# A change to a kernel

A Trainium2 kernel in raw Bass for eight cores. Each change is traced through the code before it is run; then its result is given, and at the end why.

## The inputs

From the reference program:

~~~python
kernel_name = 'mk_recurrent_d1_jaxref_1024_9c03bb'
def setup_inputs(seed: int = 0):
    np.random.seed(seed)
    _w = jnp.asarray
    def _L0_attn_setup():
        import jax, jax.numpy as jnp
        import numpy as np
        EMBED_DIM = 1024
        NUM_HEADS = 16
        HEAD_DIM = EMBED_DIM // NUM_HEADS
        BATCH = 2
        SEQ = 2048
        key = jax.random.key(seed)
        ks = jax.random.split(key, 9)
        f16 = jnp.float16
        def w(k):
            return (jax.random.normal(k, (EMBED_DIM, EMBED_DIM), dtype=jnp.float32) * 0.02).astype(f16)
        def b(k):
            return (jax.random.normal(k, (EMBED_DIM,), dtype=jnp.float32) * 0.02).astype(f16)
        hidden = (jax.random.normal(ks[0], (BATCH, SEQ, EMBED_DIM), dtype=jnp.float32) * 0.5).astype(f16)
        return {'hidden_states': hidden, 'wq': w(ks[1]), 'bq': b(ks[2]), 'wk': w(ks[3]), 'bk': b(ks[4]), 'wv': w(ks[5]), 'bv': b(ks[6]), 'wo': w(ks[7]), 'bo': b(ks[8])}
    _L0_attn_in = _L0_attn_setup()
    def _L0_ffn_setup():
        import jax, jax.numpy as jnp
        import numpy as np
        R = 64
        key = jax.random.key(seed)
        k1, k2, k3 = jax.random.split(key, 3)
        B, S, D_IN, D_OUT = (8, 4096, 1024, 1024)
        x = jax.random.normal(k1, (B, S, D_IN), dtype=jnp.float32)
        weight = jax.random.normal(k2, (D_OUT, D_IN), dtype=jnp.float32) * (1.0 / np.sqrt(D_IN))
        disha = jax.random.normal(k3, (R, D_OUT), dtype=jnp.float32) * 0.01
        return {'x': x, 'weight': weight, 'disha': disha}
    _L0_ffn_in = _L0_ffn_setup()
    _d = {
        "L0_attn_hidden_states": _L0_attn_in["hidden_states"],
        "L0_attn_wq": _L0_attn_in["wq"],
        "L0_attn_bq": _L0_attn_in["bq"],
        "L0_attn_wk": _L0_attn_in["wk"],
        "L0_attn_bk": _L0_attn_in["bk"],
        "L0_attn_wv": _L0_attn_in["wv"],
        "L0_attn_bv": _L0_attn_in["bv"],
        "L0_attn_wo": _L0_attn_in["wo"],
        "L0_attn_bo": _L0_attn_in["bo"],
        "L0_ffn_weight": _L0_ffn_in["weight"],
        "L0_ffn_disha": _L0_ffn_in["disha"],
    }
    _x0 = _d["L0_attn_hidden_states"]
    _d["L0_attn_hidden_states"] = jax.random.normal(jax.random.fold_in(jax.random.key(seed), 1), (8, 2048, 1024), dtype=_x0.dtype)
    del _x0
    return _d
~~~

## The kernel

This version passes the check below.

~~~python
import numpy as np
import concourse.bass as bass
import concourse.mybir as mybir
from concourse.bass_utils import run_bass_kernel_spmd
from contextlib import ExitStack
F32 = mybir.dt.float32
F16 = mybir.dt.float16
AF = mybir.ActivationFunctionType
ALU = mybir.AluOpType
T, E, H, D = 2048, 1024, 16, 64
NP = 128
NTT = T // NP
ECH = E // NP
NTC = 4
NPAIR = H // 2
MM_US = 0.2155
EXP_SET = "natural_log_exp_and_others"
def batches():
    out, u = [], 0
    for tc in range(NTC):
        for p in range(NPAIR):
            for sc in range(0, 4 * tc + 4, 2):
                out.append((tc, p, [(u + i, sc + i, max(0, sc + i - 4 * tc) * NP) for i in range(2)]))
                u += 2
    return out
def fillers(tc):
    n = 4 * tc
    K = [[("K", t, p), ("Q", t, p)] for t in (tc, tc + 1) for p in range(NPAIR)]
    v0, v1 = ([("V", tt, h) for tt in range(n, n + 4)] for h in range(2))
    if tc == 3:
        o = [("O", tt, h) for tt in range(12) for h in range(2)]
        return [K[2] + K[3], K[4] + K[5], K[6] + K[7] + v1[:1], v1[1:3], v1[3:] + o[:3], o[3:10], o[10:17], o[17:]]
    q = [K[1] if tc == 0 else v0, K[2] + v1[:1], K[3] + v1[1:2], K[4] + v1[2:], K[5], K[6], K[7], K[8] + K[9]]
    if tc == 2:
        v3 = [("V", tt, 0) for tt in range(12, 16)]
        q = q[:5] + [q[5] + v3[:1], q[6] + v3[1:3], v3[3:] + q[7]]
    for i in range(4):
        q[i].append(("LN", n + 4 + i))
        q[i + 1].append(("T", n + 4 + i))
    for i in range(16):
        if i // 2 == 4 * tc + (i // 2) % 4:
            q[(4 if tc == 0 else 0) + i // 2 % 4].append(("WEFF", i))
    return q
GATES = {(1, 5): (0, 1), (1, 6): (2, 3), (1, 7): (4, 5), (2, 2): (6, 7), (2, 7): (8, 9), (3, 0): (10, 11),
         (3, 2): (12, 13), (3, 3): (14, 15)}
WEIGHT = {"T": 2, "LN": 0, "WEFF": 0}
def weight(w):
    return WEIGHT.get(w[0], ECH)
def schedule():
    order, due, tiles = [], [], []
    now = [0.0]
    burst = [False]
    bs = batches()
    def later(us, *token):
        due.append((now[0] + us, len(due), token))
    def advance(us):
        now[0] += us
        for d in sorted(x for x in due if x[0] <= now[0]):
            if not (burst[0] and d[2][0] in ("LNR", "LNA", "XL")):
                due.remove(d)
                order.append(d[2])
    def tile(kind, *which):
        n = len(tiles)
        tiles.append((kind,) + which)
        return n
    def evict(n):
        kind = tiles[n][0]
        order.append(("EV", n) + tiles[n])
        if kind == "Q" and tiles[n][1] * 8 + tiles[n][2] + 3 < 32:
            order.append(("WQK", tiles[n][1] * 8 + tiles[n][2] + 3))
        if kind == "V" and tiles[n][1:] == (NTT - 1, 1):
            order.append(("BO",))
        if kind == "O":
            tt, h = tiles[n][1:]
            wait = max([0.0] + [x[0] - now[0] for x in due if x[2][0] == "NRM"])
            later(wait, "OM", n, tt, h)
            later(wait + 2.2, "ST", tt, h)
            if h == 1 and tt + 2 < 12:
                later(wait + 2.2, "XR", tt + 2)
            if (tt, h) == (3, 1):
                order.append(("XF",))
    def whole(kind, *which):
        n = tile(kind, *which)
        if kind == "T":
            order.append(("T", n) + which)
            advance(0.6)
        else:
            order.append(("MM", n, 0, ECH))
            advance(ECH * MM_US)
        evict(n)
    def ln(tt):
        order.append(("LNS", tt))
        later(2.5, "LNR", tt)
        later(4.0, "LNA", tt)
        if tt + 2 < NTT:
            later(5.5, "XL", tt + 2)
    order += [("LNS", 0), ("LNR", 0), ("LNA", 0), ("LNS", 1), ("LNR", 1), ("LNS", 2), ("LNR", 2)]
    for tt in range(4):
        whole("T", tt)
        if tt < 3:
            order.append(("LNA", tt + 1))
        if tt == 0:
            order += [("LNS", 3), ("LNR", 3)]
        if tt > 0:
            whole("V", tt - 1, 0)
    whole("V", 3, 0)
    order += [("XL", 4), ("XL", 5), ("WL", 0), ("WL", 1)]
    whole("K", 0, 0)
    whole("Q", 0, 0)
    cur = [None, 0]
    def fill(q, count):
        done = 0
        while done < count and (q or cur[0] is not None):
            if cur[0] is None:
                w = q.pop(0)
                if w[0] == "LN":
                    ln(w[1])
                    continue
                if w[0] == "WEFF":
                    order.append(w)
                    if w[1] + 2 < 2 * ECH:
                        order.append(("WL", w[1] + 2))
                    continue
                if w[0] == "T":
                    for d in sorted(x for x in due if x[2][0] in ("LNR", "LNA") and x[2][1] == w[1]):
                        due.remove(d)
                        order.append(d[2])
                    whole(*w)
                    done += 2
                    continue
                cur[0], cur[1] = tile(*w), 0
            n, a = cur
            b = min(ECH, a + count - done)
            order.append(("MM", n, a, b))
            advance((b - a) * MM_US)
            done += b - a
            cur[1] = b
            if b == ECH:
                evict(n)
                cur[0] = None
        return done
    def gate(tts):
        done = fill([], ECH)
        order.append(("SILU",))
        burst[0] = True
        for tt in tts:
            for h in range(2):
                whole("G", tt, h)
        burst[0] = False
        order.append(("EXP",))
        if tts == (14, 15):
            order.append(("WO",))
        return done
    def needed(q, want):
        done = 0
        while any(w in q for w in want) or (cur[0] is not None and tiles[cur[0]] in want):
            done += fill(q, ECH - cur[1] if cur[0] is not None else ECH)
        return done
    lag = []
    def values(b):
        tc, p, units = bs[b]
        order.append(("PV", b))
        advance(sum(2 * (512 - off) for _, _, off in units) / 2400)
        if units[1][1] == 4 * tc + 3:
            k = tc * 8 + p
            order.append(("LNK", k))
            if k < 31:
                later(2.3, "NRM", k)
            return tc, p
        return None
    xb = [(tt, h) for tt in range(12, 16) for h in range(2)]
    q, over = [], 0
    for tc in range(NTC):
        if tc == 3:
            order += [("XR", 0), ("XR", 1)]
        slots = fillers(tc)
        for p in range(NPAIR):
            mine = [b for b, x in enumerate(bs) if x[:2] == (tc, p)]
            over += needed(q, [("K", tc, p), ("Q", tc, p)])
            q += slots[p]
            quota = sum(weight(w) for w in slots[p]) - over
            act = [sum(0.22 + 2 * (512 - off) * 0.83e-3 for _, _, off in bs[b][2]) for b in mine]
            own = [sum(3 * (512 - off) / 2400 for _, _, off in bs[b][2]) + 0.2 for b in mine]
            before = (tc, p - 1) if p else (tc - 1, 7)
            if before not in GATES and before[0] >= 0:
                act[1] += 2.0
            level = (sum(own) + max(quota, 0) * MM_US) / sum(act)
            share = [max(0.0, level * a - o) / MM_US for a, o in zip(act, own)]
            scale = max(quota, 0) / sum(share)
            due_by, emitted = 0.0, 0
            for i, b in enumerate(mine):
                units = bs[b][2]
                order.extend([("S", b), ("E", b, 0)])
                advance(sum(512 - off for _, _, off in units) / 2400 + 0.2)
                lag.append(b)
                end = None
                if len(lag) > 2:
                    c, r, old = bs[lag[0]]
                    for u, sc, _ in old:
                        emitted += needed(q, [("V", sc, r // 4)])
                    end = values(lag.pop(0))
                order.append(("E", b, 1))
                if tc == 3 and p >= 6 and units[0][1] in ((2, 6, 10, 14) if p == 6 else (0, 2, 6, 8)):
                    order.append(("XB",) + xb.pop(0))
                if end in GATES:
                    emitted += gate(GATES[end])
                due_by += share[i] * scale
                want = int(due_by + 0.5) - emitted
                if want > 0:
                    emitted += fill(q, want)
            over = emitted - quota
    fill(q, 10000)
    assert not q
    last = [tile("O", tt, h) for tt in range(12, 16) for h in range(2)]
    values(lag.pop(0))
    for n in last[:2]:
        order.append(("MM", n, 0, ECH - 1))
    values(lag.pop(0))
    for n in last[2:4]:
        order.append(("MM", n, 0, ECH - 1))
    order.append(("NRM", 31))
    advance(100.0)
    for n in last[:4]:
        order.append(("MM", n, ECH - 1, ECH))
    for i, n in enumerate(last):
        if i >= 4:
            order.append(("MM", n, 0, ECH))
        order.append(("EV", n) + tiles[n])
        order.append(("ST",) + tiles[n][1:])
    assert not due and not xb
    return order, tiles
def build_program():
    nc = bass.Bass("TRN2", target_bir_lowering=False)
    x_d = nc.dram_tensor("x", [T, E], F16, kind="ExternalInput").ap()
    wqk_d = nc.dram_tensor("wqk", [NPAIR, NP, 2 * ECH * NP], F16, kind="ExternalInput").ap()
    wv_d = nc.dram_tensor("wv", [2, NP, ECH, 512], F16, kind="ExternalInput").ap()
    wo_d = nc.dram_tensor("wo", [NP, ECH, E], F16, kind="ExternalInput").ap()
    wT_d = nc.dram_tensor("wT", [E, E], F32, kind="ExternalInput").ap()
    disha_d = nc.dram_tensor("disha", [64, E], F32, kind="ExternalInput").ap()
    bqk_d = nc.dram_tensor("bqk", [NP, 2 * ECH], F16, kind="ExternalInput").ap()
    bv_d = nc.dram_tensor("bv", [1, E], F16, kind="ExternalInput").ap()
    bo_d = nc.dram_tensor("bo", [1, E], F16, kind="ExternalInput").ap()
    tri_d = nc.dram_tensor("tri", [NP, NP], F16, kind="ExternalInput").ap()
    eye_d = nc.dram_tensor("eye", [NP, NP], F16, kind="ExternalInput").ap()
    out_d = nc.dram_tensor("out", [T, E], F32, kind="ExternalOutput").ap()
    base = (nc.sbuf_base + 31) // 32 * 32
    top = nc.sbuf_top
    used = 0
    def at(name, shape, dtype, off=None):
        nonlocal used
        per = int(np.prod(shape[1:])) * mybir.dt.size(dtype)
        if off is None:
            off = used
            used += (per + 31) // 32 * 32
        assert base + off + per <= top, (name, off, per, top - base)
        return nc.alloc_sbuf_tensor_at(name, shape, dtype, offset=base + off)
    KT = at("KT", [NP, ECH, T], F16)
    Vp = at("Vp", [NP, NTT, NPAIR, 192], F16)
    XG = at("XG", [NP, NTT + 1, ECH, NP], F16)
    o_QA = used
    QA = [at(f"QA{i}", [NP, ECH, 512], F16) for i in range(NTC - 1)]
    o_weff = used
    Weff = at("Weff", [NP, ECH, E], F16)
    o_wv = used
    wv = at("wv_sb", [NP, 2, ECH, 512], F16)
    wo = at("wo_sb", [NP, ECH, E], F16, o_weff)
    QA.append(at("QA3", [NP, ECH, 512], F16, o_wv))
    esb = [at(f"esb{i}", [NP, 512], F32, o_wv + 8192 + 2048 * i) for i in range(4)]
    o_wqk = used
    wqk = [at(f"wqk{i}", [NP, 2, ECH, NP], F16) for i in range(3)]
    o_PT = used
    PT = [at(f"PT{i}", [NP, 2, 512], F16) for i in range(6)]
    Rb = [at(f"Rb{i}", [NP, 512], F32) for i in range(2)]
    xin = [at(f"xin{i}", [NP, E], F16) for i in range(2)]
    xn = at("xn", [NP, E], F16)
    tri = at("tri_sb", [NP, NP], F16)
    eye = at("eye_sb", [NP, NP], F16)
    o_bvo = used
    bvb = at("bvb", [NP, E], F16)
    bob = at("bob", [NP, E], F16, o_bvo)
    st6 = [at(f"st6_{i}", [NP, 12], F32) for i in range(2)]
    mv = [at(f"mv_{i}", [NP, 2], F32) for i in range(2)]
    lnv = [at(f"lnv_{i}", [NP, 1], F32) for i in range(2)]
    rstd = [at(f"rstd_{i}", [NP, 1], F32) for i in range(2)]
    neg2 = at("neg2", [NP, 1], F32)
    epsc = at("epsc", [NP, 1], F32)
    bqk16 = at("bqk16", [NP, 2 * ECH], F16)
    bqk = at("bqk", [NP, 2 * ECH], F32)
    xfirst = [at(f"xfirst{i}", [NP, E], F16, o_PT + 2048 * i) for i in range(4)]
    wbuf = [at(f"wbuf{i}", [NP, 512], F32, o_QA + 2 * 8192 + 2048 * i) for i in range(2)]
    D2 = at("D2", [NP, E], F32, o_QA + 2 * 8192 + 4096)
    xlast = [at(f"xlast{i}", [NP, E], F16, o_QA + 2048 * i) for i in range(4)]
    elast = [at(f"elast{i}", [NP, 512], F32, o_wqk + 2048 * i if i < 6 else o_QA + 8192 + 2048 * (i - 6))
             for i in range(8)]
    tlast = [at(f"tlast{i}", [NP, 512], F32, o_PT + 2048 * i) for i in range(6)]
    ORDER, TILES = schedule()
    BS = batches()
    UNITS = [(u, tc, p, sc, off) for tc, p, units in BS for u, sc, off in units]
    masks = list(np.cumsum([1 if sc >= 4 * tc else 0 for _, tc, _, sc, _ in UNITS]))
    nth, seen = [], {}
    for t in TILES:
        nth.append(seen.get(t[0], 0))
        seen[t[0]] = nth[-1] + 1
    o_nth = {t[1:]: nth[n] for n, t in enumerate(TILES) if t[0] == "O"}
    BY_DVE = [27, 31]
    BY_POOL = [24, 25, 26, 28, 29, 30]
    tile_no = {t: n for n, t in enumerate(TILES)}
    def bank_of(n):
        k = n - (len(TILES) - 8)
        if k < 0 or k >= 6:
            return n % 2
        return (n % 2) if k < 2 else 2 + (k - 2)
    with ExitStack() as ctx:
        e = ctx.enter_context
        PSS = e(nc.psum_tensor("PSS", [NP, 4, 512], F32))
        PSO = e(nc.psum_tensor("PSO", [NP, 2, 512], F32))
        PSF = e(nc.psum_tensor("PSF", [NP, 2, 512], F32))
        sem = lambda n: e(nc.semaphore(n))
        s_eye, s_tri, s_bqk16, s_bv, s_bo, s_d2 = (sem(n) for n in ("s_eye", "s_tri", "s_bqk16", "s_bv", "s_bo", "s_d2"))
        s_wv = [sem(f"s_wv{i}") for i in range(2)]
        s_wo = sem("s_wo")
        s_wqk = [sem(f"s_wqk{i}") for i in range(3)]
        s_wt = [sem(f"s_wt{i}") for i in range(2)]
        s_xf = [sem(f"s_xf{i}") for i in range(4)]
        s_x = [sem(f"s_x{i}") for i in range(2)]
        s_ones, s_cst, s_cst0, s_weff = sem("s_ones"), sem("s_cst"), sem("s_cst0"), sem("s_weff")
        s_st, s_mv, s_ln, s_rstd, s_xn = (sem(n) for n in ("s_st", "s_mv", "s_ln", "s_rstd", "s_xn"))
        s_xl = sem("s_xl")
        s_tile = sem("s_tile")
        s_ev = {k: sem(f"s_ev{k}") for k in "TVKQGO"}
        s_s, s_exp, s_mask, s_pv = sem("s_s"), sem("s_exp"), sem("s_mask"), sem("s_pv")
        s_lnl, s_rb, s_nrm = sem("s_lnl"), sem("s_rb"), sem("s_nrm")
        s_mul, s_add, s_addp, s_bog, s_xb = (sem(n) for n in ("s_mul", "s_add", "s_addp", "s_bog", "s_xb"))
        s_out = [sem(f"s_out{i}") for i in range(4)]
        s_outlast = sem("s_outlast")
        block = e(nc.Block())
        def ps(n):
            b = bank_of(n)
            return PSF[:, b, :] if b < 2 else PSS[:, b - 2, :]
        psT = [PSF.ap().bitcast(F16)[:, i, :] for i in range(2)]
        tri2 = bass.AP(tri.ap().tensor, tri.ap().offset, [list(tri.ap().ap[0]), [0, 2], [1, NP]])
        def out_buffer(m):
            return esb[m % 4] if m < 24 else elast[m - 24]
        def keys(tc, ec):
            return XG[:, 4 * tc + 1:4 * tc + 5, ec, :]
        @block.sync
        def sync_program(sp):
            sp.dma_start(out=xfirst[0][:], in_=x_d[0:NP, :]).then_inc(s_xf[0], 16)
            sp.dma_start(out=eye[:], in_=eye_d).then_inc(s_eye, 16)
            for tt in range(1, 3):
                sp.dma_start(out=xfirst[tt][:], in_=x_d[tt * NP:(tt + 1) * NP, :]).then_inc(s_xf[tt], 16)
            sp.dma_start(out=wv[:, 0], in_=wv_d[0]).then_inc(s_wv[0], 16)
            sp.dma_start(out=xfirst[3][:], in_=x_d[3 * NP:4 * NP, :]).then_inc(s_xf[3], 16)
            sp.dma_start(out=bvb[:], in_=bv_d.to_broadcast([NP, E])).then_inc(s_bv, 16)
            sp.dma_start(out=bqk16[:], in_=bqk_d).then_inc(s_bqk16, 16)
            sp.dma_start(out=tri[:], in_=tri_d).then_inc(s_tri, 16)
            for c in range(3):
                sp.dma_start(out=wqk[c][:], in_=wqk_d[c].rearrange(
                    "p (a e o) -> p a e o", a=2, e=ECH)).then_inc(s_wqk[c], 16)
                if c == 1:
                    sp.dma_start(out=wv[:, 1], in_=wv_d[1]).then_inc(s_wv[1], 16)
            for t in ORDER:
                if t[0] == "WQK":
                    c = t[1]
                    sp.wait_ge(s_tile, tile_no["Q", (c - 3) // 8, (c - 3) % 8] + 1)
                    sp.dma_start(out=wqk[c % 3][:], in_=wqk_d[c % 8].rearrange(
                        "p (a e o) -> p a e o", a=2, e=ECH)).then_inc(s_wqk[c % 3], 16)
                elif t[0] == "XL" and t[1] >= 4:
                    tt = t[1]
                    if tt >= 6:
                        sp.wait_ge(s_xn, tt - 1)
                    sp.dma_start(out=xin[tt % 2][:], in_=x_d[tt * NP:(tt + 1) * NP, :]).then_inc(s_x[tt % 2], 16)
                elif t[0] == "WL":
                    i, ec, h = t[1], t[1] // 2, t[1] % 2
                    if i == 0:
                        sp.dma_start(out=D2[0:64, :], in_=disha_d).then_inc(s_d2, 16)
                        sp.dma_start(out=D2[64:128, :], in_=disha_d).then_inc(s_d2, 16)
                    if i >= 2:
                        sp.wait_ge(s_weff, i - 1)
                    sp.dma_start(out=wbuf[h][:], in_=wT_d[ec * NP:(ec + 1) * NP, h * 512:(h + 1) * 512]).then_inc(
                        s_wt[h], 16)
                elif t[0] == "BO":
                    sp.wait_ge(s_ev["V"], 2 * NTT)
                    sp.dma_start(out=bob[:], in_=bo_d.to_broadcast([NP, E])).then_inc(s_bo, 16)
                elif t[0] == "WO":
                    sp.wait_ge(s_tile, tile_no["G", NTT - 1, 1] + 1)
                    sp.dma_start(out=wo[:], in_=wo_d).then_inc(s_wo, 16)
                elif t[0] == "XR":
                    tt = t[1]
                    if tt < 2:
                        sp.wait_ge(s_xn, 15 + tt)
                    else:
                        sp.wait_ge(s_add, 2 * tt - 2)
                    sp.dma_start(out=xin[tt % 2][:], in_=x_d[tt * NP:(tt + 1) * NP, :]).then_inc(s_x[tt % 2], 16)
                elif t[0] == "XF":
                    sp.wait_ge(s_tile, tile_no["O", 3, 1] + 1)
                    for i in range(4):
                        sp.dma_start(out=xlast[i][:], in_=x_d[(12 + i) * NP:(13 + i) * NP, :]).then_inc(s_xl, 16)
                elif t[0] == "ST":
                    _, tt, h = t
                    m = o_nth[tt, h]
                    if m < 24:
                        sp.wait_ge(s_add, m + 1)
                    elif m in BY_DVE:
                        sp.wait_ge(s_add, 24 + BY_DVE.index(m) + 1)
                    else:
                        sp.wait_ge(s_addp, BY_POOL.index(m) + 1)
                    sp.dma_start(out=out_d[tt * NP:(tt + 1) * NP, h * 512:(h + 1) * 512],
                                 in_=out_buffer(m)[:]).then_inc(s_out[m % 4] if m < 24 else s_outlast, 16)
            for i in range(4):
                sp.wait_ge(s_out[i], 16 * len(range(i, 24, 4)))
            sp.wait_ge(s_outlast, 16 * 8)
        @block.tensor
        def tensor_program(pe):
            pe.wait_ge(s_eye, 16)
            def bank_free(n):
                if n >= 2 and bank_of(n) < 2:
                    before = n - 2 if n < len(TILES) - 2 else n - 6
                    pe.wait_ge(s_ev[TILES[before][0]], nth[before] + 1)
            for t in ORDER:
                if t[0] == "T":
                    _, n, tt = t
                    pe.wait_ge(s_xn, tt + 1)
                    bank_free(n)
                    for j in range(ECH):
                        ins = pe.transpose(psT[n % 2][:, j * NP:(j + 1) * NP], xn[:, j * NP:(j + 1) * NP], eye[:])
                    ins.then_inc(s_tile, 1)
                elif t[0] == "MM":
                    _, n, a, b = t
                    kind, i, j = TILES[n]
                    if a == 0:
                        bank_free(n)
                        if kind == "V":
                            pe.wait_ge(s_ev["T"], i + 1)
                            pe.wait_ge(s_wv[j], 16)
                        elif kind in "KQ":
                            pe.wait_ge(s_ev["T"], 4 * i + 4)
                            pe.wait_ge(s_wqk[(8 * i + j) % 3], 16 * ((8 * i + j) // 3 + 1))
                        elif kind == "G":
                            pe.wait_ge(s_weff, 2 * ECH)
                        else:
                            pe.wait_ge(s_nrm, 8 * (i // 4) + 8 - (b < ECH))
                            pe.wait_ge(s_wo, 16)
                            if bank_of(n) >= 2:
                                pe.wait_ge(s_exp, len(UNITS))
                    elif kind == "O" and i >= 12:
                        pe.wait_ge(s_nrm, 32)
                    for ec in range(a, b):
                        if kind == "V":
                            l, r = XG[:, i + 1, ec, :], wv[:, j, ec, :]
                        elif kind == "K":
                            l, r = wqk[(8 * i + j) % 3][:, 0, ec, :], keys(i, ec)
                        elif kind == "Q":
                            l, r = wqk[(8 * i + j) % 3][:, 1, ec, :], keys(i, ec)
                        elif kind == "G":
                            l, r = XG[:, i + 1, ec, :], Weff[:, ec, j * 512:(j + 1) * 512]
                        else:
                            l, r = QA[i // 4][:, ec, i % 4 * NP:(i % 4 + 1) * NP], wo[:, ec, j * 512:(j + 1) * 512]
                        ins = pe.matmul(ps(n), l, r, start=ec == 0, stop=ec == ECH - 1)
                    if b == ECH:
                        ins.then_inc(s_tile, 1)
                elif t[0] == "S":
                    tc, p, units = BS[t[1]]
                    if units[0][1] == 0:
                        pe.wait_ge(s_ev["K"], 8 * tc + p + 1)
                        pe.wait_ge(s_ev["Q"], 8 * tc + p + 1)
                    for i, (u, sc, off) in enumerate(units):
                        if u >= 2:
                            pe.wait_ge(s_exp, u - 1)
                        for h in range(2):
                            ins = pe.matmul(PSS[:, 2 * i + h, off:512],
                                            KT[64 * h:64 * h + 64, p, sc * NP:(sc + 1) * NP],
                                            QA[tc][64 * h:64 * h + 64, p, off:512], start=True, stop=True)
                        ins.then_inc(s_s, 1)
                elif t[0] == "PV":
                    tc, p, units = BS[t[1]]
                    for u, sc, off in units:
                        if sc >= 4 * tc:
                            pe.wait_ge(s_mask, int(masks[u]))
                        else:
                            pe.wait_ge(s_exp, u + 1)
                        if sc == 0 and u > 0:
                            pe.wait_ge(s_nrm, 8 * tc + p)
                        pe.wait_ge(s_ev["V"], nth[tile_no["V", sc, p // 4]] + 1)
                        if u == 0:
                            pe.wait_ge(s_ones, 1)
                        first, last = sc == 0, sc == 4 * tc + 3
                        pe.matmul(PSO[:, 0, off:512], Vp[:, sc, p, 0:128], PT[u % 6][:, 0, off:512],
                                  start=first, stop=last)
                        pe.matmul(PSO[:, 1, off:512], Vp[:, sc, p, 64:192], PT[u % 6][:, 1, off:512],
                                  start=first, stop=last).then_inc(s_pv, 1)
        @block.vector
        def vector_program(dve):
            for t in ORDER:
                if t[0] == "LNS":
                    tt = t[1]
                    if tt < 4:
                        x = xfirst[tt]
                        dve.wait_ge(s_xf[tt], 16)
                    else:
                        x = xin[tt % 2]
                        dve.wait_ge(s_x[tt % 2], 16 * (tt // 2 - 1))
                    if tt >= 2:
                        dve.wait_ge(s_mv, tt - 1)
                    dve.bn_stats(st6[tt % 2][:, 0:6], x[:, 0:512]).then_inc(s_st, 1)
                    dve.bn_stats(st6[tt % 2][:, 6:12], x[:, 512:1024]).then_inc(s_st, 1)
                    dve.wait_ge(s_st, 2 * tt + 2)
                    if tt >= 2:
                        dve.wait_ge(s_xn, tt - 1)
                    dve.bn_aggr(mv[tt % 2][:], st6[tt % 2][:]).then_inc(s_mv, 1)
                elif t[0] == "LNA":
                    tt = t[1]
                    dve.wait_ge(s_rstd, tt + 1)
                    if tt >= 1:
                        dve.wait_ge(s_tile, tile_no["T", tt - 1] + 1)
                    x = xfirst[tt] if tt < 4 else xin[tt % 2]
                    dve.tensor_scalar(xn[:], x[:], mv[tt % 2][:, 0:1], rstd[tt % 2][:],
                                      ALU.subtract, ALU.mult).then_inc(s_xn, 1)
                elif t[0] == "WEFF":
                    ec, h = t[1] // 2, t[1] % 2
                    c = slice(h * 512, (h + 1) * 512)
                    if t[1] == 0:
                        dve.wait_ge(s_d2, 32)
                    dve.wait_ge(s_wt[h], 16 * (ec + 1))
                    dve.tensor_add(Weff[:, ec, c], wbuf[h][:], D2[:, c]).then_inc(s_weff, 1)
                elif t[0] == "EV" and t[2] == "T" and t[3] >= 4:
                    _, n, _, tt = t
                    dve.wait_ge(s_tile, n + 1)
                    dve.tensor_copy(XG[:, tt + 1, :, :].rearrange("p a b -> p (a b)"), psT[n % 2]).then_inc(s_ev["T"], 1)
                elif t[0] == "EV" and t[2] == "V":
                    _, n, _, tt, h = t
                    if tt + h == 0:
                        dve.wait_ge(s_bv, 16)
                    dve.wait_ge(s_tile, n + 1)
                    v = Vp[:, tt, 4 * h:4 * h + 4, :]
                    v = bass.AP(v.tensor, v.offset, [list(v.ap[0]), [192, 4], [128, 2], [1, 64]])
                    dve.tensor_tensor(v, ps(n).rearrange("p (a b c) -> p a b c", a=4, b=2),
                                      bvb[:, h * 512:(h + 1) * 512].rearrange("p (a b c) -> p a b c", a=4, b=2),
                                      ALU.add).then_inc(s_ev["V"], 1)
                elif t[0] == "EV" and t[2] in "KQ":
                    _, n, kind, tc, p = t
                    if kind == "K" and tc + p == 0:
                        dve.wait_ge(s_bqk16, 16)
                        dve.tensor_copy(bqk[:], bqk16[:]).then_inc(s_cst, 1)
                        dve.wait_ge(s_cst, 1)
                    dve.wait_ge(s_tile, n + 1)
                    if kind == "K":
                        dve.tensor_scalar(KT[:, p, tc * 512:(tc + 1) * 512], ps(n), bqk[:, p:p + 1], None,
                                          ALU.add).then_inc(s_ev["K"], 1)
                    else:
                        if tc == 2 and p == 0:
                            dve.wait_ge(s_weff, 2 * ECH)
                        dve.tensor_scalar(QA[tc][:, p, :], ps(n), bqk[:, 8 + p:9 + p], None,
                                          ALU.add).then_inc(s_ev["Q"], 1)
                elif t[0] == "EV" and t[2] == "O":
                    _, n, _, tt, h = t
                    m = nth[n]
                    c = slice(h * 512, (h + 1) * 512)
                    g = XG[:, tt, 4 * h:4 * h + 4, :].rearrange("p a b -> p (a b)")
                    dve.wait_ge(s_tile, n + 1)
                    dve.wait_ge(s_ev["G"], 2 * tt + h + 1)
                    if m < 24:
                        if m == 0:
                            dve.wait_ge(s_bo, 16)
                        if m >= 4:
                            dve.wait_ge(s_out[m % 4], 16 * (m // 4))
                        dve.tensor_tensor(esb[m % 4][:], ps(n), bob[:, c], ALU.add).then_inc(s_ev["O"], 1)
                    else:
                        if m == 30:
                            dve.wait_ge(s_addp, 2)
                        t_m = tlast[(m - 24) % 6]
                        dve.tensor_tensor(t_m[:], ps(n), g, ALU.mult).then_inc(s_ev["O"], 1)
                        if m in BY_DVE:
                            dve.wait_ge(s_ev["O"], m + 1)
                            dve.wait_ge(s_xb, m - 23)
                            dve.tensor_tensor(out_buffer(m)[:], out_buffer(m)[:], t_m[:], ALU.add).then_inc(s_add, 1)
                elif t[0] == "OM":
                    _, n, tt, h = t
                    m = nth[n]
                    c = slice(h * 512, (h + 1) * 512)
                    g = XG[:, tt, 4 * h:4 * h + 4, :].rearrange("p a b -> p (a b)")
                    dve.wait_ge(s_ev["O"], m + 1)
                    dve.tensor_tensor(esb[m % 4][:], esb[m % 4][:], g, ALU.mult).then_inc(s_mul, 1)
                    dve.wait_ge(s_mul, m + 1)
                    dve.wait_ge(s_x[tt % 2], 16 * (6 + tt // 2 + 1))
                    dve.tensor_tensor(esb[m % 4][:], esb[m % 4][:], xin[tt % 2][:, c], ALU.add).then_inc(s_add, 1)
                elif t[0] == "NRM":
                    k = t[1]
                    tc, p = k // 8, k % 8
                    dve.wait_ge(s_rb, k + 1)
                    dve.tensor_tensor(QA[tc][0:64, p, :], PSO[0:64, 0, :], Rb[k % 2][0:64, :], ALU.mult)
                    dve.tensor_tensor(QA[tc][64:128, p, :], PSO[64:128, 1, :], Rb[k % 2][64:128, :],
                                      ALU.mult).then_inc(s_nrm, 1)
        @block.scalar
        def scalar_program(act):
            act.preload_act_table_set(EXP_SET)
            act.wait_ge(s_cst0, 1)
            for t in ORDER:
                if t[0] == "LNR":
                    tt = t[1]
                    act.wait_ge(s_mv, tt + 1)
                    if tt >= 2:
                        act.wait_ge(s_xn, tt - 1)
                    act.activation(lnv[tt % 2][:], mv[tt % 2][:, 1:2], AF.Ln, bias=epsc[:]).then_inc(s_ln, 1)
                    act.wait_ge(s_ln, tt + 1)
                    act.activation(rstd[tt % 2][:], lnv[tt % 2][:], AF.Exp, scale=-0.5).then_inc(s_rstd, 1)
                elif t[0] == "SILU":
                    act.preload_act_table(AF.Silu)
                elif t[0] == "EXP":
                    act.preload_act_table_set(EXP_SET)
                elif t[0] == "EV" and t[2] == "G":
                    _, n, _, tt, h = t
                    act.wait_ge(s_tile, n + 1)
                    g = XG[:, tt, 4 * h:4 * h + 4, :].rearrange("p a b -> p (a b)")
                    act.activation(g, ps(n), AF.Silu).then_inc(s_ev["G"], 1)
                elif t[0] == "EV" and t[2] == "T" and t[3] < 4:
                    _, n, _, tt = t
                    act.wait_ge(s_tile, n + 1)
                    act.activation(XG[:, tt + 1, :, :].rearrange("p a b -> p (a b)"), psT[n % 2],
                                   AF.Copy).then_inc(s_ev["T"], 1)
                elif t[0] == "E":
                    tc, p, units = BS[t[1]]
                    u, sc, off = units[t[2]]
                    act.wait_ge(s_s, u + 1)
                    if u >= 6:
                        act.wait_ge(s_pv, u - 5)
                    act.activation(PT[u % 6][:, :, off:512], PSS[:, 2 * t[2]:2 * t[2] + 2, off:512],
                                   AF.Exp, bias=neg2[:], scale=0.125).then_inc(s_exp, 1)
                elif t[0] == "LNK":
                    k = t[1]
                    tc, p = k // 8, k % 8
                    act.wait_ge(s_pv, sum(8 * (4 * c + 4) for c in range(tc)) + (p + 1) * (4 * tc + 4))
                    if k >= 2:
                        act.wait_ge(s_nrm, k - 1)
                    R = Rb[k % 2]
                    act.activation(R[0:64, :], PSO[64:128, 0, :], AF.Ln)
                    act.activation(R[64:128, :], PSO[0:64, 1, :], AF.Ln).then_inc(s_lnl, 1)
                    act.wait_ge(s_lnl, k + 1)
                    act.activation(R[:], R[:], AF.Exp, scale=-1.0).then_inc(s_rb, 1)
        @block.gpsimd
        def gpsimd_program(pool):
            pool.memset(neg2[:], -2.0)
            pool.memset(epsc[:], 1e-5).then_inc(s_cst0, 1)
            pool.memset(Vp[:, :, :, 64:128].rearrange("p t q c -> p (t q) c"), 1.0).then_inc(s_ones, 1)
            pool.wait_ge(s_tri, 16)
            for t in ORDER:
                if t[0] == "S":
                    tc, p, units = BS[t[1]]
                    for u, sc, off in units:
                        if sc >= 4 * tc:
                            pool.wait_ge(s_exp, u + 1)
                            a = PT[u % 6][:, :, off:off + NP]
                            pool.tensor_tensor(a, a, tri2, ALU.mult).then_inc(s_mask, 1)
                elif t[0] == "XB":
                    _, tt, h = t
                    m = o_nth[tt, h]
                    c = slice(h * 512, (h + 1) * 512)
                    if m == 24:
                        pool.wait_ge(s_bo, 16)
                        pool.wait_ge(s_xl, 64)
                        pool.wait_ge(s_tile, tile_no["Q", 3, 7] + 1)
                    if m == 30:
                        pool.wait_ge(s_tile, tile_no["O", 7, 1] + 1)
                    pool.wait_ge(s_ev["G"], 2 * tt + h + 1)
                    g = XG[:, tt, 4 * h:4 * h + 4, :].rearrange("p a b -> p (a b)")
                    pool.tensor_tensor(out_buffer(m)[:], bob[:, c], g, ALU.mult).then_inc(s_bog, 1)
                    pool.wait_ge(s_bog, m - 23)
                    pool.tensor_tensor(out_buffer(m)[:], out_buffer(m)[:], xlast[tt - 12][:, c],
                                       ALU.add).then_inc(s_xb, 1)
                elif t[0] == "EV" and t[2] == "O":
                    _, n, _, tt, h = t
                    m = nth[n]
                    if m in BY_POOL:
                        pool.wait_ge(s_ev["O"], m + 1)
                        pool.tensor_tensor(out_buffer(m)[:], out_buffer(m)[:], tlast[(m - 24) % 6][:],
                                           ALU.add).then_inc(s_addp, 1)
    return nc
def make_inputs(inputs):
    f16 = np.float16
    x = np.asarray(inputs["L0_attn_hidden_states"])
    wq = np.asarray(inputs["L0_attn_wq"])
    wk = np.asarray(inputs["L0_attn_wk"])
    wv = np.asarray(inputs["L0_attn_wv"])
    wo = np.asarray(inputs["L0_attn_wo"])
    bq = np.asarray(inputs["L0_attn_bq"])
    bk = np.asarray(inputs["L0_attn_bk"])
    bv = np.asarray(inputs["L0_attn_bv"])
    bo = np.asarray(inputs["L0_attn_bo"])
    w = np.asarray(inputs["L0_ffn_weight"])
    disha = np.asarray(inputs["L0_ffn_disha"])
    def by_pair(a):
        return a.reshape(NPAIR, NP, ECH, NP).transpose(0, 3, 2, 1)
    def by_row(a):
        return np.ascontiguousarray(a.reshape(E, ECH, NP).transpose(2, 1, 0))
    common = dict(
        wqk=np.ascontiguousarray(np.stack([by_pair(wk), by_pair(wq)], axis=2)).reshape(NPAIR, NP, 2 * ECH * NP),
        wv=np.ascontiguousarray(by_row(wv).reshape(NP, ECH, 2, 512).transpose(2, 0, 1, 3)), wo=by_row(wo),
        wT=np.ascontiguousarray(w.T.astype(np.float32)),
        disha=np.ascontiguousarray(disha.astype(np.float32)),
        bqk=np.ascontiguousarray(np.concatenate([bk.reshape(ECH, NP).T, bq.reshape(ECH, NP).T], axis=1)),
        bv=np.ascontiguousarray(bv.reshape(1, E)),
        bo=np.ascontiguousarray(bo.reshape(1, E)),
        tri=np.triu(np.ones((NP, NP), dtype=f16)),
        eye=np.eye(NP, dtype=f16),
    )
    return [dict(x=np.ascontiguousarray(x[b]), **common) for b in range(8)]
def kernel(**inputs):
    in_maps = make_inputs(inputs)
    nc = build_program()
    res = run_bass_kernel_spmd(nc, in_maps, core_ids=list(range(8)))
    return np.stack([res.results[b]["out"] for b in range(8)], axis=0)
~~~

## The check

Each version is built for the chip and then run in the instruction-level simulator with its race detector on. The run must end, and the outputs must be finite and agree with the reference within bounds. A version can fail by a data race, a semaphore race, a deadlock, NaN or inf, wrong values, a read of memory that it has not written, or a refusal by the build. The simulator fills memory that was never written with NaN and refuses most reads of bytes that still belong to an earlier tile.

## Change 1, to the kernel above

~~~diff
--- before.py
+++ after.py
@@ -29,8 +29,12 @@
     v0, v1 = ([("V", tt, h) for tt in range(n, n + 4)] for h in range(2))
     if tc == 3:
         o = [("O", tt, h) for tt in range(12) for h in range(2)]
-        return [K[2] + K[3], K[4] + K[5], K[6] + K[7] + v1[:1], v1[1:3], v1[3:] + o[:3], o[3:10], o[10:17], o[17:]]
-    q = [K[1] if tc == 0 else v0, K[2] + v1[:1], K[3] + v1[1:2], K[4] + v1[2:], K[5], K[6], K[7], K[8] + K[9]]
+        return [K[2] + K[3] + K[4], K[5] + K[6] + K[7] + v1[:1], v1[1:3], v1[3:] + o[:1], o[1:7], o[7:13], o[13:19],
+                o[19:]]
+    if tc == 0:
+        q = [K[1] + K[2], K[3] + v1[:1], K[4] + v1[1:2], K[5] + v1[2:], K[6], K[7], K[8], K[9]]
+    else:
+        q = [v0, K[2] + v1[:1], K[3] + v1[1:2], K[4] + v1[2:], K[5], K[6], K[7], K[8] + K[9]]
     if tc == 2:
         v3 = [("V", tt, 0) for tt in range(12, 16)]
         q = q[:5] + [q[5] + v3[:1], q[6] + v3[1:3], v3[3:] + q[7]]
@@ -41,8 +45,8 @@
         if i // 2 == 4 * tc + (i // 2) % 4:
             q[(4 if tc == 0 else 0) + i // 2 % 4].append(("WEFF", i))
     return q
-GATES = {(1, 5): (0, 1), (1, 6): (2, 3), (1, 7): (4, 5), (2, 2): (6, 7), (2, 7): (8, 9), (3, 0): (10, 11),
-         (3, 2): (12, 13), (3, 3): (14, 15)}
+GATES = {(1, 5): (0, 1), (1, 6): (2, 3), (1, 7): (4, 5), (2, 2): (6, 7), (2, 6): (8, 9), (2, 7): (10, 11),
+         (3, 1): (12, 13), (3, 2): (14, 15)}
 WEIGHT = {"T": 2, "LN": 0, "WEFF": 0}
 def weight(w):
     return WEIGHT.get(w[0], ECH)
@@ -56,9 +60,12 @@
     def advance(us):
         now[0] += us
         for d in sorted(x for x in due if x[0] <= now[0]):
-            if not (burst[0] and d[2][0] in ("LNR", "LNA", "XL")):
-                due.remove(d)
-                order.append(d[2])
+            if burst[0] and d[2][0] in ("LNR", "LNA", "XL"):
+                continue
+            if d[2][0] in ("LNS", "LNA", "WEFF", "WL", "XL") and any(x[2][0] == "NRM" for x in due):
+                continue
+            due.remove(d)
+            order.append(d[2])
     def tile(kind, *which):
         n = len(tiles)
         tiles.append((kind,) + which)
@@ -89,11 +96,12 @@
             advance(ECH * MM_US)
         evict(n)
     def ln(tt):
-        order.append(("LNS", tt))
-        later(2.5, "LNR", tt)
-        later(4.0, "LNA", tt)
+        wait = max([0.0] + [x[0] - now[0] for x in due if x[2][0] == "NRM"])
+        later(wait, "LNS", tt)
+        later(wait + 2.5, "LNR", tt)
+        later(wait + 4.0, "LNA", tt)
         if tt + 2 < NTT:
-            later(5.5, "XL", tt + 2)
+            later(wait + 5.5, "XL", tt + 2)
     order += [("LNS", 0), ("LNR", 0), ("LNA", 0), ("LNS", 1), ("LNR", 1), ("LNS", 2), ("LNR", 2)]
     for tt in range(4):
         whole("T", tt)
@@ -117,12 +125,12 @@
                     ln(w[1])
                     continue
                 if w[0] == "WEFF":
-                    order.append(w)
+                    later(0.0, *w)
                     if w[1] + 2 < 2 * ECH:
-                        order.append(("WL", w[1] + 2))
+                        later(0.01, "WL", w[1] + 2)
                     continue
                 if w[0] == "T":
-                    for d in sorted(x for x in due if x[2][0] in ("LNR", "LNA") and x[2][1] == w[1]):
+                    for d in sorted(x for x in due if x[2][0] in ("LNS", "LNR", "LNA") and x[2][1] == w[1]):
                         due.remove(d)
                         order.append(d[2])
                     whole(*w)
@@ -200,10 +208,10 @@
                         emitted += needed(q, [("V", sc, r // 4)])
                     end = values(lag.pop(0))
                 order.append(("E", b, 1))
-                if tc == 3 and p >= 6 and units[0][1] in ((2, 6, 10, 14) if p == 6 else (0, 2, 6, 8)):
+                if tc == 3 and (p, i) in ((5, 2), (5, 5), (6, 0), (6, 3), (6, 6), (7, 1), (7, 3), (7, 5)):
                     order.append(("XB",) + xb.pop(0))
                 if end in GATES:
-                    emitted += gate(GATES[end])
+                    emitted += fill(q, ECH) + gate(GATES[end])
                 due_by += share[i] * scale
                 want = int(due_by + 0.5) - emitted
                 if want > 0:
@@ -641,6 +649,7 @@
         def gpsimd_program(pool):
             pool.memset(neg2[:], -2.0)
             pool.memset(epsc[:], 1e-5).then_inc(s_cst0, 1)
+            pool.wait_ge(s_xn, 4)
             pool.memset(Vp[:, :, :, 64:128].rearrange("p t q c -> p (t q) c"), 1.0).then_inc(s_ones, 1)
             pool.wait_ge(s_tri, 16)
             for t in ORDER:
~~~

### Trace

1. The diff in order.
 - `fillers`, tc 3: moves K/Q, V h=1 and O tiles among the eight slots.
 - `fillers`, tc 0: K moved one slot earlier.
 - `GATES`: (8,9), (10,11), (12,13), (14,15) now hang on (2,6), (2,7), (3,1), (3,2).
 - `advance`: DVE and load tokens are held while an `NRM` is due.
 - `ln`, `WEFF`, `T`: `LNS`, `WEFF`, `WL` go through `later`; `T` also pulls `LNS`.
 - `XB`: new positions; touches elast, xlast, s_xl, s_bog, s_xb.
 - Gate call: `fill(q, ECH)` is put before `gate(...)`.
 - Pool: `wait_ge(s_xn, 4)` before the ones memset.

2. Pool wait. Does s_xn reach 4 without the memset? `LNA` needs s_rstd, which needs `s_cst0`, and that is incremented by the memset of `epsc` just before the new wait. The T tiles between need s_ev["T"] from ScalarE, whose only prior wait is s_cst0. `s_ones` is waited for only at u == 0 in PV, after T 0 to 3. No cycle. The ones go to columns 64:128; V evictions write 0:64 and 128:192.

3. tc 0 slots. K[1]+K[2] in slot 0 still leaves K(0,p) ahead of pair p, because `needed(q, [("K", tc, p), ("Q", tc, p)])` pulls them. The wqk reload waits on `tile_no["Q", ...]` by name. No count is hard-coded.

4. Deferred LNS and WEFF. Could `T` come before its own normalisation? The pull now names `("LNS", "LNR", "LNA")`, and their due times are ordered wait, +2.5, +4.0. A `WEFF` i and `WL` i+2 sit 0.01 apart with the same hold condition, and `sorted` keeps that order. The sync wait `s_weff >= i-1` guards wbuf. G tiles wait `s_weff, 2 * ECH`. These close.

5. Gates overwrite XG. G(tt) writes XG slot tt, which holds x tile tt-1. Gate (12,13) overwrites x tiles 11 and 12, whose readers are K/Q(3,*), V(12,*) and G(11), G(12). With the two-batch lag, `end == (3,1)` occurs at p=2, i=1. Slots 0 and 1 hold K[2] to K[7] and v1[0] = V(12,1); each pair's quota runs out its queue, so those are issued. Gate (14,15) overwrites x tiles 13 and 14; V(13,1) and V(14,1) are slot 2, finished before p=3. Nothing is lost here.

6. The new `fill(q, ECH)` before the gate. What is in q at the last gate? The lag: at p=3, i=0 the list is (2,6), (2,7), (3,0) by pair and batch, and (2,6) pops. At i=1, (2,7) pops, so `end == (3,2)`, which is in `GATES`, with tiles (14,15). The queue for p=3 is `v1[3:] + o[:1]` = V(15,1), O(0,0).

7. How much is emitted before that? First p=2: quota 16, V(13,1) and V(14,1). At i=0 two steps; at i=1 fill 8 gives six of V(13,1) and two of V(14,1); the gate's `fill([], ECH)` gives the last six. Emitted is 16, so over = 0 and q is empty.
 For p=3, quota = 16. A full batch has act = 2 × (0.22 + 1024 × 0.00083) = 2.14 and own = 2 × 0.64 + 0.2 = 1.48. The sixth batch has act 1.93, own 1.32; the seventh (from zero) 1.08 and 0.68. Sums are 15.84 and 10.88. `before` is (3,2), in GATES, so no 2.0 is added. level = (10.88 + 3.448) / 15.84 = 0.9045. Share of i=0 is (1.936 - 1.48) / 0.2155 = 2.1, scale about 1, so `int(2.1 + 0.5)` = 2. V(15,1) has steps 0 and 1 issued.

8. At i=1, `fill(q, 8)`: V(15,1) takes a=2, b=8, done=6, then `evict`. The loop goes on: w = O(0,0), b = min(8, 0+8-6) = 2, so `("MM", n, 0, 2)` enters the order. Then `gate` calls `fill([], ECH)`, which adds `("MM", n, 2, 8)` and evicts O(0,0). Only afterwards come SILU, G(14,0) to G(15,1), EXP and `order.append(("WO",))`.

9. What does the PE do at that MM? kind is O and a == 0, so it runs `pe.wait_ge(s_wo, 16)`. The only increment of s_wo is sync's `dma_start(out=wo[:], ...)`, preceded by `sp.wait_ge(s_tile, tile_no["G", NTT - 1, 1] + 1)`. s_tile is raised only by PE tiles, and G(15,1) stands after O(0,0) in the PE's program. PE waits for wo, sync waits for G(15,1): a closed cycle that timing cannot open.

10. Could rounding spare it? That needs zero steps of V(15,1) issued at i=0, so that fill 8 ends exactly at V. The share is 2.1, far above 0.5, and `needed` adds none: the values popped at i=0 and i=1 belong to pair 2, with r // 4 = 0. In the earlier code the last gate was `end == (3,3)`, at p=4, i=1, with V(15,1) at the head of the slot and no fill of q in front; `fill([], ECH)` stopped at V(15,1), so O(0,0) followed WO.

11. Remaining: XB. m=24 at p=5, i=2 waits `s_xl, 64`, hence O(3,1) = o[7], first in slot 5, ahead of the masks of i=6. m=30 at p=7, i=3 waits for O(7,1) = o[15], in slot 6. Both look reachable, but the run stops earlier.

12. Weighing. No race was found before p=3 of tc 3. The cycle of steps 8 and 9 follows from the static order and is met on every schedule. The forecast is a deadlock, with the PE at O(0,0) on s_wo.

Verdict before the run: it deadlocks (chance of passing: 3 in 100).

### Result

The version deadlocked.

~~~text
DeadlockException: Deadlock detected!
simulate(): machine quiescent with 5 timeline(s) still parked — deadlock:
  Core 0: PE waits for SP, SP waits for DVE, DVE waits for PE.
  Core 0: PE is stuck at I-3614 (EventSemaphore, just before kernel.py:467): s_wo (Sem108) is 0 and must be >= 16. SP I-249 (DMACopy, kernel.py:395) would add 16, but comes 3 instructions after I-246, where SP is stuck.
  Core 0: SP is stuck at I-246 (EventSemaphore, just before kernel.py:416): s_add (Sem145) is 0 and must be >= 1. DVE I-5069 (TensorTensor, kernel.py:594) would add 1, but comes 8 instructions after I-5061, where DVE is stuck; 25 more instructions would add to it.
  Core 0: DVE is stuck at I-5061 (EventSemaphore, just before kernel.py:575): s_tile (Sem130) is 140 and must be >= 141. PE I-3622 (Matmult, kernel.py:467) would add 1, but comes 8 instructions after I-3614, where PE is stuck; 35 more instructions would add to it.
  Core 0: ACT is stuck at I-6367 (EventSemaphore, just before kernel.py:623): s_tile (Sem130) is 140 and must be >= 142. PE I-3622 (Matmult, kernel.py:467) would add 1, but comes 8 instructions after I-3614, where PE is stuck; 35 more instructions would add to it.
  Core 0: PL is stuck at I-6857 (EventSemaphore, just before kernel.py:662): s_exp (Sem138) is 244 and must be >= 253. ACT I-6378 (Activation, kernel.py:635) would add 1, but comes 11 instructions after I-6367, where ACT is stuck; 75 more instructions would add to it.
~~~

## Trying a fix

Steps 8 and 9 found it: PE at `s_wo` 0 of 16 is O(0,0). SP stands at that tile's `ST` (`s_add` 0 of 1), three instructions before the wo load; DVE needs `s_tile` 141, O(0,0) itself. The last gate must run without an O tile before `WO`.

~~~diff
--- before.py
+++ after.py
@@ -212,5 +212,5 @@
                     order.append(("XB",) + xb.pop(0))
                 if end in GATES:
-                    emitted += fill(q, ECH) + gate(GATES[end])
+                    emitted += (fill(q, ECH) if GATES[end] != (14, 15) else 0) + gate(GATES[end])
                 due_by += share[i] * scale
                 want = int(due_by + 0.5) - emitted
~~~

At the last gate `fill([], ECH)` now ends V(15,1) alone, so O(0,0) and its `ST` follow `WO`; the other gates keep their fill, having no O tile queued. What stays untested is everything after that gate: the moved `XB` waits for O(3,1) and O(7,1), and the reuse of `esb`. Both tiles stand in the order ahead of the masks of the pair's seventh batch, and each `OM` falls well before its buffer's next eviction. A pass is likely. Chance of passing: 88 in 100.

The patched version passed the check.

The pass confirms that with no fill of the queue ahead of the last gate O(0,0) comes after `WO` and the circular wait is gone; the patched version was not run on a chip. The patch cures the fault and gives up only that fill: V(15,1) still ends in `fill([], ECH)`, and all eight steps of O(0,0), two from that fill and six from `fill([], ECH)`, move behind the gate. Leaving O(0,0) to slot 4 in `fillers` would be another place; it was not run.

## Why change 1 failed

The rule comes from the code: in a static order, a wait must not stand in its own queue ahead of the work that its increment depends on. Before the change, `gate` itself called only `fill([], ECH)`, which ends the tile in hand and takes nothing from the queue. A chip would hang too, since these waits are in the program; not run.

The trace in hindsight. Steps 6 to 9 decided it: V(15,1) partly issued, `fill(q, ECH)` spilling into O(0,0), and s_wo coming only after the last gate. The recount gives the same 15.84, 10.88 and 2.1; the level of step 7 is 0.9043 when the sum 15.844 is not rounded first, which still gives two steps at i=0.

Step 9 is false about the parked wait: "sync waits for G(15,1)". SP was stopped earlier, at the store of O(0,0), which had been queued ahead of `WO`. The wait on G(15,1) lies further on in SP's queue and would block as well.

Two side remarks are inexact without changing the forecast. Step 2 calls `s_cst0` ScalarE's only prior wait, but the `LNR` tokens ahead of the first T eviction also wait for s_mv, s_ln and, at tile 2, s_xn. Step 5 leaves out K/Q(2,*) and V(11,*) as readers of x tile 11.

The failing run settles that it gets as far as O(0,0) without an earlier reported failure. The XB placement of step 11 and the new Pool wait of step 2 stand in the patched version, which passed.

To carry over. When a static scheduler gains a filler call ahead of a point that releases a load, count the steps issued there, and check that no spilled tile needs that load, and that none puts in front of it, in the load's own queue, a wait that depends on it.
